# Edge-placement prologue rewritten in half precision: indices split into three parts, one-hot layout with the batch innermost, and block results evacuated by ScalarE

A Trainium2 kernel in raw Bass, reviewed for correctness before it was run.

## The reference

~~~python
import numpy as np
import jax
import jax.numpy as jnp
def _softmax(x, axis=-1):
    return jax.nn.softmax(x, axis=axis)
def _gelu(x):
    return jax.nn.gelu(x, approximate=True)
def _silu(x):
    return jax.nn.silu(x)
def _sigmoid(x):
    return jax.nn.sigmoid(x)
def _layernorm(x, axis=-1, eps=1e-05):
    m = jnp.mean(x, axis=axis, keepdims=True)
    v = jnp.var(x, axis=axis, keepdims=True)
    return (x - m) / jnp.sqrt(v + eps)
def _scatter_add(tgt, idx, src, axis=0):
    return tgt.at[idx].add(src)
def _segment_sum(src, seg, n):
    return jax.ops.segment_sum(src, seg, n)
kernel_name = 'mk_gnn_preln_d1_gnn_r32_bec49b'
def setup_inputs(seed: int=0):
    np.random.seed(seed)
    _w = jnp.asarray
    def _rec_inputs():
        import jax
        import jax.numpy as jnp
        _gk = jax.random.key(seed)
        x = -0.0006008 + 1.001 * jax.random.normal(jax.random.fold_in(_gk, 1), (50000, 256), jnp.float32)
        src = jax.random.randint(jax.random.fold_in(_gk, 2), (50000,), 0, 50000, jnp.int32)
        dst = jax.random.randint(jax.random.fold_in(_gk, 3), (50000,), 0, 50000, jnp.int32)
        _o = jnp.argsort(dst, stable=True)
        src = src[_o]
        dst = dst[_o]
        edge_type_2 = jax.random.randint(jax.random.fold_in(_gk, 12), (50000,), 0, 2, jnp.int32)
        return (x, src, dst, edge_type_2)
    x, src, dst, edge_type_2 = _rec_inputs()
    def _L0_gnn_setup():
        import jax, jax.numpy as jnp
        import numpy as np
        N_NODES = 10000
        N_EDGES = 10000
        D = 256
        D_OUT = 256
        NUM_REL = 2
        key = jax.random.key(seed)
        ks = jax.random.split(key, 16)
        s = 1.0 / np.sqrt(D)
        inp = {}
        inp['feat'] = jax.random.normal(ks[0], (N_NODES, D), dtype=jnp.float32)
        inp['src'] = jax.random.randint(ks[1], (N_EDGES,), 0, N_NODES, dtype=jnp.int32)
        inp['dst'] = jax.random.randint(ks[2], (N_EDGES,), 0, N_NODES, dtype=jnp.int32)
        inp['rel'] = jax.random.randint(ks[3], (N_EDGES,), 0, NUM_REL, dtype=jnp.int32)
        inp['W_rel'] = jax.random.normal(ks[4], (NUM_REL, D, D), dtype=jnp.float32) * s
        inp['b_rel'] = jax.random.normal(ks[5], (NUM_REL, D), dtype=jnp.float32) * s
        inp['W_ih'] = jax.random.normal(ks[6], (4 * D, D), dtype=jnp.float32) * s
        inp['b_ih'] = jax.random.normal(ks[7], (4 * D,), dtype=jnp.float32) * s
        inp['b_hh'] = jax.random.normal(ks[8], (4 * D,), dtype=jnp.float32) * s
        h = D // 2
        inp['W1'] = jax.random.normal(ks[9], (h, D), dtype=jnp.float32) * s
        inp['b1'] = jax.random.normal(ks[10], (h,), dtype=jnp.float32) * s
        inp['W2'] = jax.random.normal(ks[11], (h, h), dtype=jnp.float32) * (1.0 / np.sqrt(h))
        inp['b2'] = jax.random.normal(ks[12], (h,), dtype=jnp.float32) * (1.0 / np.sqrt(h))
        inp['W3'] = jax.random.normal(ks[13], (D_OUT, h), dtype=jnp.float32) * (1.0 / np.sqrt(h))
        inp['b3'] = jax.random.normal(ks[14], (D_OUT,), dtype=jnp.float32) * (1.0 / np.sqrt(h))
        return inp
    _L0_gnn_all = _L0_gnn_setup()
    _L0_gnn_in = {k: v for k, v in _L0_gnn_all.items() if k in ('W_rel', 'b_rel', 'W_ih', 'b_ih', 'b_hh', 'W1', 'b1', 'W2', 'b2', 'W3', 'b3')}
    del _L0_gnn_all
    return {'x': x, 'src': src, 'dst': dst, 'edge_type_2': edge_type_2, 'L0_gnn_W_rel': _L0_gnn_in['W_rel'], 'L0_gnn_b_rel': _L0_gnn_in['b_rel'], 'L0_gnn_W_ih': _L0_gnn_in['W_ih'], 'L0_gnn_b_ih': _L0_gnn_in['b_ih'], 'L0_gnn_b_hh': _L0_gnn_in['b_hh'], 'L0_gnn_W1': _L0_gnn_in['W1'], 'L0_gnn_b1': _L0_gnn_in['b1'], 'L0_gnn_W2': _L0_gnn_in['W2'], 'L0_gnn_b2': _L0_gnn_in['b2'], 'L0_gnn_W3': _L0_gnn_in['W3'], 'L0_gnn_b3': _L0_gnn_in['b3']}
def reference(x, src, dst, edge_type_2, L0_gnn_W_rel, L0_gnn_b_rel, L0_gnn_W_ih, L0_gnn_b_ih, L0_gnn_b_hh, L0_gnn_W1, L0_gnn_b1, L0_gnn_W2, L0_gnn_b2, L0_gnn_W3, L0_gnn_b3):
    import jax
    import jax.numpy as jnp
    def _L0_gnn_ref(feat, src, dst, rel, W_rel, b_rel, W_ih, b_ih, b_hh, W1, b1, W2, b2, W3, b3):
        import jax, jax.numpy as jnp
        import numpy as np
        N_NODES = 10000
        N_EDGES = 10000
        D = 256
        D_OUT = 256
        NUM_REL = 2
        n_nodes = feat.shape[0]
        S = feat[src]
        def edge_nn(x, W, b):
            h = jax.nn.relu(x @ W.T + b)
            return jax.nn.relu(h @ W.T + b)
        msgs = jnp.zeros_like(S)
        for r in range(W_rel.shape[0]):
            msgs = jnp.where((rel == r)[:, None], edge_nn(S, W_rel[r], b_rel[r]), msgs)
        agg = jax.ops.segment_sum(msgs, dst, num_segments=n_nodes)
        gates = agg @ W_ih.T + b_ih + b_hh
        i, f, g, o = jnp.split(gates, 4, axis=-1)
        c = jax.nn.sigmoid(i) * jnp.tanh(g)
        hn = jax.nn.sigmoid(o) * jnp.tanh(c)
        x = jax.nn.relu(hn @ W1.T + b1)
        x = jax.nn.relu(x @ W2.T + b2)
        return x @ W3.T + b3
    h = jnp.maximum(_layernorm(x, axis=-1), 0.0)
    x = x + _L0_gnn_ref(h, src, dst, edge_type_2, L0_gnn_W_rel, L0_gnn_b_rel, L0_gnn_W_ih, L0_gnn_b_ih, L0_gnn_b_hh, L0_gnn_W1, L0_gnn_b1, L0_gnn_W2, L0_gnn_b2, L0_gnn_W3, L0_gnn_b3)
    return x
_drawn_inputs = setup_inputs
def setup_inputs(seed=0):
    import zlib
    import numpy as np
    out = dict(_drawn_inputs(seed))
    spreads = {}
    factors = {'L0_gnn_b_rel': 8.0, 'L0_gnn_b_ih': 8.0, 'L0_gnn_b_hh': 8.0}
    for name, (base, spread) in spreads.items():
        noise = np.random.default_rng([zlib.crc32(name.encode()), seed]).standard_normal(out[name].shape)
        drawn = base * np.exp(spread * noise) if base else spread * noise
        out[name] = jnp.asarray(drawn.astype(out[name].dtype))
    for name, factor in factors.items():
        out[name] = (out[name] * factor).astype(out[name].dtype)
    return out
~~~

## The kernel before

This version passed the check below.

Parts that the change does not touch are left out, as marked.

~~~python
import concourse.bass as bass
from concourse import mybir
from contextlib import ExitStack
F32 = mybir.dt.float32
F32R = mybir.dt.float32r
F16 = mybir.dt.float16
I32 = mybir.dt.int32
ALU = mybir.AluOpType
ACT = mybir.ActivationFunctionType
P = 128
D = 256
KH = D // P
NODES = 50000
EDGES = 50000
NUM_REL = 2
LN_EPS = 1e-5
BLOCKS = 4
ROWS = 125
COLS = EDGES // BLOCKS // ROWS
PAIR = 2 * P
BLOCK_PAIRS = (ROWS * COLS + 2 * (PAIR - 1)) // PAIR
BLOCK_TILES = 2 * BLOCK_PAIRS
BLOCK_SLOTS = BLOCK_PAIRS * PAIR
PAIRS = BLOCKS * BLOCK_PAIRS
TILES = 2 * PAIRS
NPAY = 2
BATCH = 10
BATCHES = COLS // BATCH
SPARE = 65536.0
FAR = 1.0e6
AGG_ROWS = -(-(NODES + PAIR) // P) * P
AGG_PART = AGG_ROWS // P * D
ZERO_REPS = 48
ZERO_W = AGG_PART // ZERO_REPS
assert ZERO_W * ZERO_REPS == AGG_PART
ZERO_DMAS = 6
UNIT = 512
UT = UNIT // P
UNITS = -(-NODES // UNIT)
CHUNKS = 6
WEIGHT_LOADS = 17
CHUNK_ROWS = [0, 512, 768, 128, 640, 896]
RH = D // 2
class At:
    def __init__(self, j, u, unroll):
        self.j, self.u, self.unroll = j, u, unroll
    def __add__(self, off):
        return At(self.j, self.u + off, self.unroll)
    def __sub__(self, off):
        return At(self.j, self.u - off, self.unroll)
# ... lines 51 to 60 left out
def wait_from(eng, sem, value):
    if not isinstance(value, int) or value > 0:
        eng.wait_ge(sem, value)
def run_steps(eng, first, loop_from, loop_to, last, unroll, step):
    for n in range(first, loop_from):
        step(At(0, n, unroll))
# ... lines 67 to 71 left out
def build(nc, x, src, dst, rel, w_rel, b_rel, w_ih, b_ih, b_hh, w1, b1, w2, b2, w3, b3, out):
    ctx = ExitStack()
    with ctx:
        ctx.enter_context(nc.allow_non_contiguous_dma(reason="bias columns, once"))
        def sb(name, shape, dt=F32):
            return ctx.enter_context(nc.sbuf_tensor(name, shape, dt))
        def sem(name):
            return ctx.enter_context(nc.semaphore(name))
        bank = [ctx.enter_context(nc.psum_tensor(f"bank{i}", [P, 512], F32)) for i in range(8)]
        agg = nc.dram_tensor("agg", (AGG_ROWS, D), F32).ap()
        dst_rows = nc.dram_tensor("dst_rows", (TILES, P), F32).ap()
# ... lines 83 to 94 left out
        REL_W = KH * 2 * D
# ... lines 96 to 121 left out
        m_hi = sb("m_hi", [P, 2, 2 * D], F16)
        m_lo = sb("m_lo", [P, 2, 2 * D], F16)
        same = sb("same", [P, 2, 3, P], F16)
        same_before = sb("same_before", [P, 2, 3, P], F16)
        count_tmp = sb("count_tmp", [P, 2, 3, P], F16)
        before = sb("before", [P, 4, 2])
        idx_f = sb("idx_f", [P, 4, 2])
        scatter_idx = sb("scatter_idx", [P, 4, 2], I32)
        summed = sb("summed", [P, 2, 2, D])
        prep_ctx = ExitStack()
        def tmp(name, shape, dt=F32):
            return prep_ctx.enter_context(nc.sbuf_tensor(name, shape, dt))
        upper = tmp("upper", [P, P])
        zeros = tmp("zeros", [P, ZERO_W])
        edge_i = tmp("edge_i", [ROWS, 3, BLOCKS, COLS], I32)
        rel_f = tmp("rel_f", [ROWS, BLOCKS, COLS])
        is_rel = tmp("is_rel", [ROWS, 2, BLOCKS, COLS])
        cum = tmp("cum", [ROWS, 2, BLOCKS, COLS])
        row_total = tmp("row_total", [ROWS, 2 * BLOCKS])
        prefix = tmp("prefix", [P, 4 * BLOCKS])
        slot_a = tmp("slot_a", [ROWS, BLOCKS, COLS])
        slot_b = tmp("slot_b", [ROWS, BLOCKS, COLS])
        slot_i = tmp("slot_i", [ROWS, BLOCKS, COLS], I32)
        tile_i = tmp("tile_i", [ROWS, BLOCKS, COLS], I32)
        tile_f = tmp("tile_f", [ROWS, BLOCKS * COLS])
        lane_f = tmp("lane_f", [ROWS, BLOCKS * COLS])
        pay_f = tmp("pay_f", [ROWS, NPAY, BLOCKS * COLS])
        hot_lane = tmp("hot_lane", [ROWS, 2, BATCH, P])
        hot_is = tmp("hot_is", [ROWS, 2, BATCH, BLOCK_TILES])
        hot_tile = tmp("hot_tile", [ROWS, 2, BATCH, NPAY, BLOCK_TILES])
        dst_mark = tmp("dst_mark", [P, BLOCKS, BLOCK_TILES])
        dst_row_sb = tmp("dst_row_sb", [BLOCK_TILES, BLOCKS, P])
        rel_nat = tmp("rel_nat", [P, NUM_REL, KH, D])
        ih_nat = tmp("ih_nat", [P, CHUNKS, D])
        w1_nat = tmp("w1_nat", [P, D])
        w2_nat = tmp("w2_nat", [P, RH])
        w3_nat = tmp("w3_nat", [P, KH, RH])
        brel_row = tmp("brel_row", [2, NUM_REL * D])
        brel_hi = tmp("brel_hi", [2, NUM_REL * D], F16)
        prep_ctx.close()
        agg_in = sb("agg_in", [P, 2, UT, D])
# ... lines 163 to 171 left out
        hn = sb("hn", [P, 2, UNIT])
        hn_hi = sb("hn_hi", [P, 2, KH, UNIT], F16)
        hn_lo = sb("hn_lo", [P, 2, KH, UNIT], F16)
        x1 = sb("x1", [P, UNIT])
        x1_hi = sb("x1_hi", [P, UNIT], F16)
        x1_lo = sb("x1_lo", [P, UNIT], F16)
        x2 = sb("x2", [P, UNIT])
        x2_hi = sb("x2_hi", [P, UNIT], F16)
        x2_lo = sb("x2_lo", [P, UNIT], F16)
        y = sb("y", [P, 2, UT, D])
        edges_in = sem("edges_in")
        weights_in = sem("weights_in")
        consts = sem("consts")
        zero_tile = sem("zero_tile")
        agg_zeroed = sem("agg_zeroed")
        prep = sem("prep")
        totals_ready = sem("totals_ready")
        prefix_ready = sem("prefix_ready")
        prefix_read = sem("prefix_read")
        hot_is_ready = sem("hot_is_ready")
        hot_src_ready = sem("hot_src_ready")
        hot_dst_ready = sem("hot_dst_ready")
        hot_used = sem("hot_used")
        block_placed = sem("block_placed")
        pair_rel_ready = sem("pair_rel_ready")
        src_slots_ready = sem("src_slots_ready")
        dst_slots_ready = sem("dst_slots_ready")
        dst_turned = sem("dst_turned")
        dst_row_ready = sem("dst_row_ready")
        dst_rows_stored = sem("dst_rows_stored")
        ident_ready = sem("ident_ready")
        w_turned = sem("w_turned")
        w_hi = sem("w_hi")
        w_lo = sem("w_lo")
# ... lines 206 to 275 left out
        GROUPS = weight_groups()
        W_BANK = [bank[4 + g % 4] for g in range(len(GROUPS))]
        def part_view(b, lo, hi, k):
            v = b[:, lo:hi]
            return v.rearrange("p (k o) -> p k o", k=k) if k > 1 else v
        def plain(ap):
            return ap.bitcast(F32) if ap.dtype == F32R else ap
        B_T, B_H, B_M, B_G = (bank[0:2], bank[2:4], bank[4:6], bank[6:8])
        N_T, N_C, N_X, N_Y = (bank[0:2], bank[2:5], bank[5], bank[6:8])
        EDGE_RUN = dict(loop_from=8, loop_to=PAIRS - 8, unroll=4)
        NODE_RUN = dict(loop_from=4, loop_to=UNITS - 4, unroll=2)
        def unit_rows(u):
            return min(u * UNIT, NODES - UNIT) if isinstance(u, int) else u * UNIT
        def unit_view(t, u):
            return t[bass.ds(unit_rows(u), UNIT), :].rearrange("(p t) d -> p t d", t=UT)
        block = ctx.enter_context(nc.Block())
        @block.sync
        def _(sp):
            for i, t in enumerate((src, dst, rel)):
                sp.dma_start(edge_i[:, i, :, :], t.rearrange("(b p c) -> p b c", b=BLOCKS, c=COLS)).then_inc(edges_in, 16)
            for r in range(NUM_REL):
                sp.dma_start(rel_nat[:, r, :, :], w_rel[r, :, :].rearrange("(c p) i -> p c i", p=P)).then_inc(weights_in, 16)
# ... lines 298 to 301 left out
            sp.dma_start(w3_nat[:, :, :], w3.rearrange("(c p) i -> p c i", p=P)).then_inc(weights_in, 16)
            sp.dma_start(brel_row[:, :], b_rel.rearrange("r d -> (r d)").partition_broadcast(2)).then_inc(weights_in, 16)
            sp.dma_start(bih_col[:, :], b_ih.rearrange("(c p) -> p c", p=P)).then_inc(weights_in, 16)
            sp.dma_start(bhh_col[:, :], b_hh.rearrange("(c p) -> p c", p=P)).then_inc(weights_in, 16)
            sp.dma_start(b1_col[:, :], b1.rearrange("(p c) -> p c", c=1)).then_inc(weights_in, 16)
            sp.dma_start(b2_col[:, :], b2.rearrange("(p c) -> p c", c=1)).then_inc(weights_in, 16)
            sp.dma_start(b3_all[:, :], b3.partition_broadcast(P)).then_inc(weights_in, 16)
            sp.wait_ge(dst_row_ready, 1)
            sp.dma_start(dst_rows.rearrange("(b t) p -> t b p", b=BLOCKS), dst_row_sb[:, :, :]).then_inc(dst_rows_stored, 16)
            sp.wait_ge(src_slots_ready, BLOCKS)
            sp.wait_ge(dst_rows_stored, 16)
            def step(at):
                k = at + 6
                if k.within(PAIRS):
                    wait_from(sp, gathered[k.slot(4)], k.turn(4) * 32)
                    sp.dma_start(src_ring[:, k.slot(4), :], src_slot[:, bass.ds(k.n * 2, 2)]).then_inc(src_loaded[k.slot(4)], 16)
                k = at
                if k.within(PAIRS):
                    wait_from(sp, same_ready, k.n - 3)
                    sp.dma_start(dst_ring[:, k.slot(4), :],
                                 dst_rows[bass.ds(k.n * 2, 2), :].rearrange("t p -> (t p)").partition_broadcast(P)
                                 ).then_inc(dst_loaded[k.slot(4)], 16)
            run_steps(sp, -6, last=PAIRS, step=step, **EDGE_RUN)
# ... lines 325 to 341 left out
            for s in range(2):
                sp.wait_ge(stored[s], 16 * len(range(s, UNITS, 2)))
        @block.gpsimd
        def _(pool):
            nc.gpsimd.iota(iotaf[:, :], [[1, P]], base=0, channel_multiplier=0,
                           allow_small_or_imprecise_dtypes=True)
            nc.gpsimd.iota(part_id[:, :], [[1, 1]], base=0, channel_multiplier=1,
                           allow_small_or_imprecise_dtypes=True)
            nc.gpsimd.iota(spare_row[:, :], [[P, 2]], base=NODES, channel_multiplier=1,
                           allow_small_or_imprecise_dtypes=True)
            nc.gpsimd.iota(pair_start[:, :, :], [[0, BLOCKS], [PAIR, BLOCK_PAIRS]], base=0, channel_multiplier=0,
                           allow_small_or_imprecise_dtypes=True)
            nc.gpsimd.memset(ones[:, :], 1.0)
            nc.gpsimd.memset(ones16[:, :], 1.0)
            nc.gpsimd.memset(eps[:, :], LN_EPS).then_inc(consts, 1)
            def times_dst(n, q):
                pool.wait_ge(hot_is_ready, n + 1)
                wait_from(pool, hot_used, n - 1)
                nc.gpsimd.tensor_tensor(hot_tile[:, q, :, 1, :], hot_is[:, q, :, :],
                                        pay_f[:, 1, bass.ds(n * BATCH, BATCH)].unsqueeze(2).to_broadcast(
                                            [ROWS, BATCH, BLOCK_TILES]), ALU.mult).then_inc(hot_dst_ready, 1)
            times_dst(0, 0)
            times_dst(1, 1)
            with pool.Fori(1, BLOCKS * BATCHES // 2) as g:
                for q in range(2):
                    times_dst(g * 2 + q, q)
            def step(at):
                k = at - 4
                if k.within(PAIRS):
                    pool.wait_ge(idx_ready, k.n + 1)
                    pool.wait_ge(summed_ready, k.n + 1)
                    if isinstance(k.n, int) and k.n == 0:
                        pool.wait_ge(agg_zeroed, 16 * ZERO_DMAS)
                    wait_from(pool, scattered, k.n * 32)
                    pool.sem_inc(scatters_cleared, 1)
                    for t in range(2):
                        nc.gpsimd.indirect_dma_start(
                            out=agg[:, :],
                            out_offset=bass.IndirectOffsetOnAxis(ap=scatter_idx[:, k.slot(4), t:t + 1], axis=0),
                            in_=summed[:, k.slot(2), t, :], in_offset=None, compute_op=ALU.add).then_inc(scattered, 16)
                k = at + 4
                if k.within(PAIRS):
# ... lines 384 to 386 left out
                    for t in range(2):
                        nc.gpsimd.indirect_dma_start(
                            out=xg[:, k.slot(4), t, :], out_offset=None, in_=x[:, :],
                            in_offset=bass.IndirectOffsetOnAxis(ap=src_ring[:, k.slot(4), t:t + 1], axis=0)
                        ).then_inc(gathered[k.slot(4)], 16)
            run_steps(pool, -4, last=PAIRS + 4, step=step, **EDGE_RUN)
            pool.wait_ge(weights_in, 16 * WEIGHT_LOADS)
            def node_step(at):
                k = at - 1
                if k.within(UNITS):
                    pool.wait_ge(x_loaded[k.slot(2)], 16 * (k.turn(2) + 1))
                    wait_from(pool, y_ready, k.n - 1)
                    nc.gpsimd.tensor_tensor(xb[:, k.slot(2), :, :], x_in[:, k.slot(2), :, :],
                                            b3_all[:, :].unsqueeze(1).to_broadcast([P, UT, D]), ALU.add).then_inc(xb_ready, 1)
            run_steps(pool, 1, last=UNITS + 1, step=node_step, **NODE_RUN)
        @block.scalar
        def _(act):
            act.wait_ge(zero_tile, 1)
            act.wait_ge(edges_in, 48)
            act.wait_ge(weights_in, 16 * WEIGHT_LOADS)
            agg_z = agg.rearrange("(p r) d -> p (r d)", p=P).rearrange("p (n w) -> p n w", w=ZERO_W)
            per = ZERO_REPS // ZERO_DMAS
            for i in range(ZERO_DMAS):
                act.dma_start(agg_z[:, i * per:(i + 1) * per, :],
                              zeros[:, :].unsqueeze(1).to_broadcast([P, per, ZERO_W])).then_inc(agg_zeroed, 16)
            for g, (_, targets) in enumerate(GROUPS):
                act.wait_ge(w_turned, g + 1)
                for lo, hi, to_hi, _, k in targets:
                    last = nc.scalar.copy(to_hi, part_view(W_BANK[g], lo, hi, k))
                last.then_inc(w_hi, 1)
            act.wait_ge(consts, 1)
            def step(at):
                k = at - 4
                if k.within(PAIRS):
                    act.wait_ge(sum_done, k.n + 1)
                    wait_from(act, scattered, (k.n - 1) * 32)
                    nc.scalar.copy(summed[:, k.slot(2), :, :].rearrange("p t d -> p (t d)"),
                                   B_G[k.slot(2)][:, :]).then_inc(summed_ready, 1)
                k = at
                if k.within(PAIRS):
                    act.wait_ge(s_turned, k.n + 1)
                    nc.scalar.activation(s_hi[:, k.slot(2), :], B_T[k.slot(2)][:, :], ACT.Relu).then_inc(s_hi_ready, 1)
                k = at - 3
                if k.within(PAIRS):
                    act.wait_ge(same_before_ready, k.n + 1)
                    nc.scalar.activation(count_tmp[:, k.slot(2), 0, :], same_before[:, k.slot(2), 0, :], ACT.Copy,
                                         accum_out=before[:, k.slot(4), 0:1])
# ... lines 434 to 436 left out
                if k.within(PAIRS):
                    act.wait_ge(var_ready, k.n + 1)
                    nc.scalar.activation(std[:, k.slot(2), :], mean_var[:, k.slot(4), :, 1], ACT.Sqrt,
                                         bias=eps[:, 0:1]).then_inc(std_ready, 1)
                k = at - 1
                if k.within(PAIRS):
                    act.wait_ge(h_done, k.n + 1)
                    nc.scalar.activation(h_hi[:, k.slot(2), :], B_H[k.slot(2)][:, :], ACT.Relu).then_inc(h_hi_ready, 1)
                k = at + 1
                if k.within(PAIRS):
                    act.wait_ge(shift_ready, k.n + 1)
                    for t in range(2):
                        last = nc.scalar.activation(xn[:, k.slot(2), t, :], xg[:, k.slot(4), t, :], ACT.Identity,
# ... lines 450 to 452 left out
                if k.within(PAIRS):
                    act.wait_ge(m_done, k.n + 1)
                    nc.scalar.activation(m_hi[:, k.slot(2), :], B_M[k.slot(2)][:, :], ACT.Relu).then_inc(m_hi_ready, 1)
            run_steps(act, -2, last=PAIRS + 4, step=step, **EDGE_RUN)
            def gate(k, c):
                half = c // 3
                to, fn = ((g_i, ACT.Sigmoid), (g_g, ACT.Tanh), (g_o, ACT.Sigmoid))[c % 3]
                act.wait_ge(chunk_done, k.n * CHUNKS + c + 1)
                col = CHUNK_ROWS[c] // P
                nc.scalar.activation(to[:, half, :], N_C[c % 3][:, :], fn,
                                     bias=gate_b[:, col:col + 1]).then_inc(gate_ready, 1)
            def tanh_cell(k, half):
                act.wait_ge(cell_ready, k.n * KH + half + 1)
                nc.scalar.activation(tcell[:, half, :], cell[:, half, :], ACT.Tanh).then_inc(tcell_ready, 1)
            def node_step(at):
# ... lines 468 to 472 left out
                if k.within(UNITS):
                    act.wait_ge(x1_done, k.n + 1)
                    nc.scalar.activation(x1[:, :], N_X[:, :], ACT.Relu, bias=b1_col[:, 0:1]).then_inc(x1_f_ready, 1)
                if at.within(UNITS):
                    gate(at, 3)
                k = at + 1
                if k.within(UNITS):
                    act.wait_ge(a_turned, k.n + 1)
                    for h in range(KH):
                        nc.scalar.copy(a_hi[:, k.slot(2), h, :], N_T[h][:, :]).then_inc(a_hi_ready, 1)
                if at.within(UNITS):
                    gate(at, 4)
                k = at - 1
                if k.within(UNITS):
                    act.wait_ge(x2_done, k.n + 1)
                    nc.scalar.activation(x2[:, :], N_X[:, :], ACT.Relu, bias=b2_col[:, 0:1]).then_inc(x2_f_ready, 1)
                if at.within(UNITS):
# ... lines 490 to 493 left out
        def _(dve):
            done = [0]
            def chained(ins):
                done[0] += 1
                ins.then_inc(prep, 1)
                dve.wait_ge(prep, done[0])
            nc.vector.memset(zeros[:, :], 0.0).then_inc(zero_tile, 1)
            dve.wait_ge(consts, 1)
            nc.vector.tensor_scalar(ident[:, :], iotaf[:, :], part_id[:, 0:1], None, ALU.is_equal)
            nc.vector.tensor_scalar(upper[:, :], iotaf[:, :], part_id[:, 0:1], None, ALU.is_gt).then_inc(ident_ready, 1)
            nc.vector.memset(earlier[:, 1, :], 1.0)
            for tile in (0, 2):
                nc.vector.tensor_scalar(earlier[:, tile, :], iotaf[:, :], part_id[:, 0:1], None, ALU.is_lt)
            nc.vector.memset(brel_parts[:, :], 0.0)
            dve.wait_ge(edges_in, 48)
            chained(nc.vector.tensor_copy(rel_f[:, :, :], edge_i[:, 2, :, :]))
            for r in range(NUM_REL):
                last = nc.vector.tensor_scalar(is_rel[:, r, :, :], rel_f[:, :, :], float(r), None, ALU.is_equal)
            chained(last)
            for r in range(NUM_REL):
                for b in range(BLOCKS):
                    last = nc.vector.tensor_tensor_scan(cum[:, r, b, :], is_rel[:, r, b, :], zeros[0:ROWS, 0:COLS], 0.0,
                                                        ALU.add, ALU.add)
            chained(last)
            nc.vector.tensor_copy(row_total[:, :].rearrange("p (r b) -> p r b", r=2), cum[:, :, :, COLS - 1]).then_inc(totals_ready, 1)
            nc.vector.tensor_copy(pay_f[:, 0, :], edge_i[:, 0, :, :].rearrange("p b c -> p (b c)"))
            nc.vector.tensor_scalar(pay_f[:, 1, :], edge_i[:, 1, :, :].rearrange("p b c -> p (b c)"), 1.0, None, ALU.add)
            dve.wait_ge(prefix_ready, 1)
            nc.vector.tensor_copy(prefix[:, :], bank[0][:, 0:4 * BLOCKS]).then_inc(prefix_read, 1)
            dve.wait_ge(prefix_read, 1)
            nc.vector.tensor_tensor(pair_rel[:, :].rearrange("p (b q) -> p b q", b=BLOCKS), pair_start[:, :, :],
                                    prefix[0:1, 2 * BLOCKS:3 * BLOCKS].unsqueeze(2).to_broadcast([1, BLOCKS, BLOCK_PAIRS]),
                                    ALU.is_ge).then_inc(pair_rel_ready, 1)
            for b in range(BLOCKS):
                nc.vector.tensor_scalar(slot_a[:, b, :], cum[:, 0, b, :], prefix[0:ROWS, b:b + 1],
                                        -1.0 - BLOCK_SLOTS, ALU.add, ALU.add)
                last = nc.vector.tensor_scalar(slot_b[:, b, :], cum[:, 1, b, :], prefix[0:ROWS, BLOCKS + b:BLOCKS + b + 1],
                                               -1.0, ALU.add, ALU.mult)
            chained(last)
            nc.vector.tensor_tensor(slot_a[:, :, :], slot_a[:, :, :], is_rel[:, 0, :, :], ALU.mult)
            chained(nc.vector.tensor_tensor(slot_b[:, :, :], slot_b[:, :, :], is_rel[:, 1, :, :], ALU.mult))
            chained(nc.vector.scalar_tensor_tensor(out=slot_i[:, :, :].rearrange("p b c -> p (b c)"),
                                                   in0=slot_a[:, :, :].rearrange("p b c -> p (b c)"),
                                                   scalar=float(BLOCK_SLOTS),
                                                   in1=slot_b[:, :, :].rearrange("p b c -> p (b c)"),
                                                   op0=ALU.add, op1=ALU.add))
            chained(nc.vector.tensor_scalar(tile_i[:, :, :], slot_i[:, :, :], 7, None, ALU.arith_shift_right))
            chained(nc.vector.tensor_copy(tile_f[:, :], tile_i[:, :, :].rearrange("p b c -> p (b c)")))
            chained(nc.vector.tensor_scalar(tile_i[:, :, :], slot_i[:, :, :], P - 1, None, ALU.bitwise_and))
            chained(nc.vector.tensor_copy(lane_f[:, :], tile_i[:, :, :].rearrange("p b c -> p (b c)")))
            for g, (_, targets) in enumerate(GROUPS):
                dve.wait_ge(w_hi, g + 1)
                for lo, hi, to_hi, to_lo, k in targets:
                    last = nc.vector.tensor_tensor(to_lo, part_view(W_BANK[g], lo, hi, k), plain(to_hi), ALU.subtract)
                last.then_inc(w_lo, 1)
            dve.wait_ge(weights_in, 16 * WEIGHT_LOADS)
            nc.vector.tensor_tensor(gate_b[:, :], bih_col[:, :], bhh_col[:, :], ALU.add)
            chained(nc.vector.tensor_copy(brel_hi[:, :], brel_row[:, :]))
            chained(nc.vector.tensor_tensor(brel_parts[0:2, :], brel_row[:, :], brel_hi[:, :], ALU.subtract))
            nc.vector.tensor_copy(brel_parts[0:1, :], brel_hi[0:1, :]).then_inc(bias_ready, 1)
            def wide(ap, width):
                return ap.unsqueeze(2).to_broadcast([ROWS, BATCH, width])
            def is_tile(n, q):
                wait_from(dve, hot_src_ready, n - 1)
                wait_from(dve, hot_dst_ready, n - 1)
                nc.vector.tensor_tensor(hot_is[:, q, :, :],
                                        iotaf[0:ROWS, 0:BLOCK_TILES].unsqueeze(1).to_broadcast([ROWS, BATCH, BLOCK_TILES]),
                                        wide(tile_f[:, bass.ds(n * BATCH, BATCH)], BLOCK_TILES),
                                        ALU.is_equal).then_inc(hot_is_ready, 1)
            def times_src(n, q):
                dve.wait_ge(hot_is_ready, n + 1)
                wait_from(dve, hot_used, n - 1)
                nc.vector.tensor_tensor(hot_tile[:, q, :, 0, :], hot_is[:, q, :, :],
                                        wide(pay_f[:, 0, bass.ds(n * BATCH, BATCH)], BLOCK_TILES), ALU.mult)
                nc.vector.tensor_tensor(hot_lane[:, q, :, :], iotaf[0:ROWS, :].unsqueeze(1).to_broadcast([ROWS, BATCH, P]),
                                        wide(lane_f[:, bass.ds(n * BATCH, BATCH)], P),
                                        ALU.is_equal).then_inc(hot_src_ready, 1)
            is_tile(0, 0)
            for b in range(BLOCKS):
                first = b * BATCHES
                for n in range(first, first + 2):
                    is_tile(n + 1, (n + 1) % 2)
                    times_src(n, n % 2)
                with dve.Fori(first // 2 + 1, first // 2 + BATCHES // 2 - 1) as g:
                    for q in range(2):
                        is_tile(g * 2 + q + 1, (q + 1) % 2)
                        times_src(g * 2 + q, q)
                for n in range(first + BATCHES - 2, first + BATCHES):
                    if n + 1 < BLOCKS * BATCHES:
                        is_tile(n + 1, (n + 1) % 2)
                    times_src(n, n % 2)
                dve.wait_ge(block_placed, b + 1)
                cols = slice(b * BLOCK_TILES, (b + 1) * BLOCK_TILES)
                nc.vector.tensor_copy(src_slot[:, cols], bank[b][:, 0:BLOCK_TILES]).then_inc(src_slots_ready, 1)
                to = bank[b][:, BLOCK_TILES:2 * BLOCK_TILES]
                chained(nc.vector.tensor_scalar(dst_mark[:, b, :], to, 0.0, FAR, ALU.is_equal, ALU.mult))
                nc.vector.scalar_tensor_tensor(out=dst_slot[:, cols], in0=to, scalar=-1.0,
                                               in1=dst_mark[:, b, :], op0=ALU.add, op1=ALU.add).then_inc(dst_slots_ready, 1)
            dve.wait_ge(dst_turned, 1)
            for b in range(BLOCKS):
                last = nc.vector.tensor_copy(dst_row_sb[:, b, :], bank[4][0:BLOCK_TILES, b * P:(b + 1) * P])
            last.then_inc(dst_row_ready, 1)
            dve.wait_ge(dst_slots_ready, BLOCKS)
            def step(at):
                k = at + 2
                if k.within(PAIRS):
                    dve.wait_ge(stats_ready, k.n + 1)
                k = at - 3
                if k.within(PAIRS):
                    dve.wait_ge(m_hi_ready, k.n + 1)
                    nc.vector.scalar_tensor_tensor(out=m_lo[:, k.slot(2), :], in0=B_M[k.slot(2)][:, :], scalar=0.0,
                                                   in1=m_hi[:, k.slot(2), :], op0=ALU.max,
                                                   op1=ALU.subtract).then_inc(m_ready, 1)
                k = at + 2
# ... lines 608 to 612 left out
                if k.within(PAIRS):
                    dve.wait_ge(s_hi_ready, k.n + 1)
                    nc.vector.scalar_tensor_tensor(out=s_lo[:, k.slot(2), :], in0=B_T[k.slot(2)][:, :], scalar=0.0,
                                                   in1=s_hi[:, k.slot(2), :], op0=ALU.max,
                                                   op1=ALU.subtract).then_inc(s_ready, 1)
                k = at - 2
                if k.within(PAIRS):
# ... lines 620 to 624 left out
                    nc.vector.tensor_scalar(same[:, k.slot(2), 1:3, :].rearrange("p a b -> p (a b)"), dst_ring[:, k.slot(4), :],
                                            dst_slot[:, bass.ds(k.n * 2 + 1, 1)], None, ALU.is_equal).then_inc(same_ready, 1)
                k = at - 1
                if k.within(PAIRS):
# ... lines 629 to 637 left out
                if k.within(PAIRS):
                    dve.wait_ge(before_ready, k.n + 1)
                    nc.vector.scalar_tensor_tensor(out=idx_f[:, k.slot(4), :], in0=before[:, k.slot(4), :], scalar=SPARE,
                                                   in1=dst_slot[:, bass.ds(k.n * 2, 2)], op0=ALU.mult,
                                                   op1=ALU.add).then_inc(idx_f_ready, 1)
                k = at + 2
                if k.within(PAIRS):
                    dve.wait_ge(rstd_ready, k.n + 1)
                    nc.vector.scalar_tensor_tensor(out=shift[:, k.slot(2), :], in0=mean_var[:, k.slot(4), :, 0], scalar=-1.0,
                                                   in1=rstd[:, k.slot(2), :], op0=ALU.mult,
                                                   op1=ALU.mult).then_inc(shift_ready, 1)
                k = at + 3
                if k.within(PAIRS):
# ... lines 651 to 655 left out
                if k.within(PAIRS):
                    dve.wait_ge(same_ready, k.n + 1)
                    nc.vector.tensor_tensor(same_before[:, k.slot(2), :, :].rearrange("p a b -> p (a b)"),
                                            same[:, k.slot(2), :, :].rearrange("p a b -> p (a b)"),
                                            earlier[:, :, :].rearrange("p a b -> p (a b)"),
                                            ALU.mult).then_inc(same_before_ready, 1)
                k = at - 3
                if k.within(PAIRS):
# ... lines 664 to 667 left out
            def cell_of(k, half):
                dve.wait_ge(gate_ready, k.n * CHUNKS + half * 3 + 2)
                nc.vector.tensor_tensor(cell[:, half, :], g_i[:, half, :], g_g[:, half, :], ALU.mult).then_inc(cell_ready, 1)
            def hidden(k, half):
                dve.wait_ge(tcell_ready, k.n * KH + half + 1)
                nc.vector.tensor_tensor(hn[:, half, :], g_o[:, half, :], tcell[:, half, :], ALU.mult).then_inc(hn_f_ready, 1)
            def hidden_hi(k, half):
                dve.wait_ge(hn_f_ready, k.n * KH + half + 1)
# ... lines 676 to 731 left out
            run_steps(dve, -1, last=UNITS + 2, step=node_step, **NODE_RUN)
        @block.tensor
        def _(pe):
            pe.wait_ge(ident_ready, 1)
            pe.wait_ge(totals_ready, 1)
            nc.tensor.matmul(bank[0][:, 0:2 * BLOCKS], upper[0:ROWS, :], row_total[:, :], start=True, stop=True)
            nc.tensor.matmul(bank[0][:, 2 * BLOCKS:4 * BLOCKS], ones[0:ROWS, :], row_total[:, :],
                             start=True, stop=True).then_inc(prefix_ready, 1)
            pe.wait_ge(weights_in, 16 * WEIGHT_LOADS)
            for g, (blocks, _) in enumerate(GROUPS):
                wait_from(pe, w_lo, g - 3)
                for i, w in enumerate(blocks):
                    last = nc.tensor.transpose(W_BANK[g][:, i * P:(i + 1) * P], w, ident[:, :])
                last.then_inc(w_turned, 1)
            def place(n, b, q):
                pe.wait_ge(hot_src_ready, n + 1)
                pe.wait_ge(hot_dst_ready, n + 1)
                for c in range(BATCH):
                    last = nc.tensor.matmul(bank[b][:, 0:NPAY * BLOCK_TILES], hot_lane[:, q, c, :],
                                            hot_tile[:, q, c, :, :].rearrange("p n t -> p (n t)"), start=False, stop=False)
                last.then_inc(hot_used, 1)
            def clear(b, start):
                return nc.tensor.matmul(bank[b][:, 0:NPAY * BLOCK_TILES], zeros[:, 0:P],
                                        zeros[:, 0:NPAY * BLOCK_TILES], start=start, stop=not start)
            pe.wait_ge(zero_tile, 1)
            pe.wait_ge(prefix_read, 1)
            for b in range(BLOCKS):
                clear(b, True)
                with pe.Fori(b * BATCHES // 2, (b + 1) * BATCHES // 2) as g:
                    for q in range(2):
                        place(g * 2 + q, b, q)
                clear(b, False).then_inc(block_placed, 1)
            pe.wait_ge(w_lo, len(GROUPS))
            pe.wait_ge(dst_slots_ready, BLOCKS)
            for b in range(BLOCKS):
                last = nc.tensor.transpose(bank[4][0:BLOCK_TILES, b * P:(b + 1) * P],
                                           dst_slot[:, b * BLOCK_TILES:(b + 1) * BLOCK_TILES], ident[:, :])
            last.then_inc(dst_turned, 1)
            pe.wait_ge(bias_ready, 1)
            pe.wait_ge(pair_rel_ready, 1)
            pe.wait_ge(dst_row_ready, 1)
            def products(parts):
                (a_h, a_l), (b_h, b_l) = parts
                return (a_h, b_h), (a_l, b_h), (a_h, b_l)
            def step(at):
                k = at
                if k.within(PAIRS):
                    pe.wait_ge(normed, k.n + 1)
                    for h in range(KH):
                        for t in range(2):
                            c = h * PAIR + t * P
                            last = nc.tensor.transpose(B_T[k.slot(2)][:, c:c + P],
                                                       xn[:, k.slot(2), t, h * P:(h + 1) * P], ident[:, :])
                    last.then_inc(s_turned, 1)
# ... lines 786 to 902 left out
_INS = ['x', 'src', 'dst', 'edge_type_2', 'L0_gnn_W_rel', 'L0_gnn_b_rel', 'L0_gnn_W_ih', 'L0_gnn_b_ih',
        'L0_gnn_b_hh', 'L0_gnn_W1', 'L0_gnn_b1', 'L0_gnn_W2', 'L0_gnn_b2', 'L0_gnn_W3', 'L0_gnn_b3']
def kernel(**inputs):
# ... lines 906 to 911 left out
    for name in _INS:
        a = _np.ascontiguousarray(inputs[name])
        arrays[f"in_{name}"] = a
        args.append(nc.dram_tensor(f"in_{name}", a.shape, _mybir.dt.from_np(a.dtype), kind="ExternalInput").ap())
    args.append(nc.dram_tensor("out_0", (NODES, D), _mybir.dt.float32, kind="ExternalOutput").ap())
# ... lines 917 to 920 left out
~~~

## The change

The prologue sorts edges into slots with one-hot matmuls, and this version moves those one-hots and payloads from fp32 to fp16 so VectorE and TensorE handle them faster. Source and destination indices are split into three fields of at most 11 bits, which fp16 holds exactly, and are joined again after the matmuls with an integer shift, a mask and multiply-adds. The batch becomes the innermost dimension, so the broadcast operands have unit step. ScalarE copies each finished PSUM bank to SBUF as int32, which lets VectorE run through all four blocks without stopping.

~~~diff
--- before.py
+++ after.py
@@ -22,9 +22,12 @@
 BLOCK_TILES = 2 * BLOCK_PAIRS
 BLOCK_SLOTS = BLOCK_PAIRS * PAIR
 PAIRS = BLOCKS * BLOCK_PAIRS
 TILES = 2 * PAIRS
-NPAY = 2
+PARTS = 3
+SRC_LOW, DST_LOW = 5, 10
+DST_HIGH = NODES.bit_length() - DST_LOW
+assert max(NODES.bit_length() - SRC_LOW, SRC_LOW + DST_HIGH, DST_LOW) <= 11
 BATCH = 10
 BATCHES = COLS // BATCH
 SPARE = 65536.0
 FAR = 1.0e6
@@ -142,15 +145,23 @@
         slot_a = tmp("slot_a", [ROWS, BLOCKS, COLS])
         slot_b = tmp("slot_b", [ROWS, BLOCKS, COLS])
         slot_i = tmp("slot_i", [ROWS, BLOCKS, COLS], I32)
         tile_i = tmp("tile_i", [ROWS, BLOCKS, COLS], I32)
-        tile_f = tmp("tile_f", [ROWS, BLOCKS * COLS])
-        lane_f = tmp("lane_f", [ROWS, BLOCKS * COLS])
-        pay_f = tmp("pay_f", [ROWS, NPAY, BLOCKS * COLS])
-        hot_lane = tmp("hot_lane", [ROWS, 2, BATCH, P])
-        hot_is = tmp("hot_is", [ROWS, 2, BATCH, BLOCK_TILES])
-        hot_tile = tmp("hot_tile", [ROWS, 2, BATCH, NPAY, BLOCK_TILES])
-        dst_mark = tmp("dst_mark", [P, BLOCKS, BLOCK_TILES])
+        tile16 = tmp("tile16", [ROWS, BLOCKS * COLS], F16)
+        lane16 = tmp("lane16", [ROWS, BLOCKS * COLS], F16)
+        parts_i = tmp("parts_i", [ROWS, PARTS, BLOCKS * COLS], I32)
+        mixed_i = tmp("mixed_i", [ROWS, 2, BLOCKS * COLS], I32)
+        dst_1 = tmp("dst_1", [ROWS, BLOCKS * COLS], I32)
+        parts16 = tmp("parts16", [ROWS, PARTS, BLOCKS * COLS], F16)
+        iota16 = tmp("iota16", [ROWS, P, BATCH], F16)
+        hot_lane = tmp("hot_lane", [ROWS, 2, P, BATCH], F16)
+        hot_is = tmp("hot_is", [ROWS, 2, BLOCK_TILES, BATCH], F16)
+        hot_tile = tmp("hot_tile", [ROWS, 2, PARTS, BLOCK_TILES, BATCH], F16)
+        placed = tmp("placed", [P, PARTS, BLOCKS * BLOCK_TILES], I32)
+        src_rest = tmp("src_rest", [P, BLOCKS * BLOCK_TILES], I32)
+        dst_high = tmp("dst_high", [P, BLOCKS * BLOCK_TILES], I32)
+        dst_plus = tmp("dst_plus", [P, BLOCKS * BLOCK_TILES])
+        dst_mark = tmp("dst_mark", [P, BLOCKS * BLOCK_TILES])
         dst_row_sb = tmp("dst_row_sb", [BLOCK_TILES, BLOCKS, P])
         rel_nat = tmp("rel_nat", [P, NUM_REL, KH, D])
         ih_nat = tmp("ih_nat", [P, CHUNKS, D])
         w1_nat = tmp("w1_nat", [P, D])
@@ -188,12 +199,14 @@
         totals_ready = sem("totals_ready")
         prefix_ready = sem("prefix_ready")
         prefix_read = sem("prefix_read")
         hot_is_ready = sem("hot_is_ready")
-        hot_src_ready = sem("hot_src_ready")
-        hot_dst_ready = sem("hot_dst_ready")
+        iota_ready = sem("iota_ready")
+        hot_ready = sem("hot_ready")
+        hot_last_ready = sem("hot_last_ready")
         hot_used = sem("hot_used")
         block_placed = sem("block_placed")
+        block_out = sem("block_out")
         pair_rel_ready = sem("pair_rel_ready")
         src_slots_ready = sem("src_slots_ready")
         dst_slots_ready = sem("dst_slots_ready")
         dst_turned = sem("dst_turned")
@@ -307,9 +320,9 @@
             sp.dma_start(b2_col[:, :], b2.rearrange("(p c) -> p c", c=1)).then_inc(weights_in, 16)
             sp.dma_start(b3_all[:, :], b3.partition_broadcast(P)).then_inc(weights_in, 16)
             sp.wait_ge(dst_row_ready, 1)
             sp.dma_start(dst_rows.rearrange("(b t) p -> t b p", b=BLOCKS), dst_row_sb[:, :, :]).then_inc(dst_rows_stored, 16)
-            sp.wait_ge(src_slots_ready, BLOCKS)
+            sp.wait_ge(src_slots_ready, 1)
             sp.wait_ge(dst_rows_stored, 16)
             def step(at):
                 k = at + 6
                 if k.within(PAIRS):
@@ -353,19 +366,19 @@
                            allow_small_or_imprecise_dtypes=True)
             nc.gpsimd.memset(ones[:, :], 1.0)
             nc.gpsimd.memset(ones16[:, :], 1.0)
             nc.gpsimd.memset(eps[:, :], LN_EPS).then_inc(consts, 1)
-            def times_dst(n, q):
+            def times_last_part(n, q):
                 pool.wait_ge(hot_is_ready, n + 1)
                 wait_from(pool, hot_used, n - 1)
-                nc.gpsimd.tensor_tensor(hot_tile[:, q, :, 1, :], hot_is[:, q, :, :],
-                                        pay_f[:, 1, bass.ds(n * BATCH, BATCH)].unsqueeze(2).to_broadcast(
-                                            [ROWS, BATCH, BLOCK_TILES]), ALU.mult).then_inc(hot_dst_ready, 1)
-            times_dst(0, 0)
-            times_dst(1, 1)
+                nc.gpsimd.tensor_tensor(hot_tile[:, q, PARTS - 1, :, :], hot_is[:, q, :, :],
+                                        parts16[:, PARTS - 1, bass.ds(n * BATCH, BATCH)].unsqueeze(1).to_broadcast(
+                                            [ROWS, BLOCK_TILES, BATCH]), ALU.mult).then_inc(hot_last_ready, 1)
+            times_last_part(0, 0)
+            times_last_part(1, 1)
             with pool.Fori(1, BLOCKS * BATCHES // 2) as g:
                 for q in range(2):
-                    times_dst(g * 2 + q, q)
+                    times_last_part(g * 2 + q, q)
             def step(at):
                 k = at - 4
                 if k.within(PAIRS):
                     pool.wait_ge(idx_ready, k.n + 1)
@@ -408,14 +421,19 @@
             per = ZERO_REPS // ZERO_DMAS
             for i in range(ZERO_DMAS):
                 act.dma_start(agg_z[:, i * per:(i + 1) * per, :],
                               zeros[:, :].unsqueeze(1).to_broadcast([P, per, ZERO_W])).then_inc(agg_zeroed, 16)
+            act.wait_ge(consts, 1)
+            nc.scalar.copy(iota16[:, :, :], iotaf[0:ROWS, :].unsqueeze(2).to_broadcast([ROWS, P, BATCH])).then_inc(iota_ready, 1)
             for g, (_, targets) in enumerate(GROUPS):
                 act.wait_ge(w_turned, g + 1)
                 for lo, hi, to_hi, _, k in targets:
                     last = nc.scalar.copy(to_hi, part_view(W_BANK[g], lo, hi, k))
                 last.then_inc(w_hi, 1)
-            act.wait_ge(consts, 1)
+            for b in range(BLOCKS):
+                act.wait_ge(block_placed, b + 1)
+                nc.scalar.copy(placed[:, :, b * BLOCK_TILES:(b + 1) * BLOCK_TILES],
+                               bank[b][:, 0:PARTS * BLOCK_TILES].rearrange("p (n t) -> p n t", n=PARTS)).then_inc(block_out, 1)
             def step(at):
                 k = at - 4
                 if k.within(PAIRS):
                     act.wait_ge(sum_done, k.n + 1)
@@ -515,10 +533,16 @@
                     last = nc.vector.tensor_tensor_scan(cum[:, r, b, :], is_rel[:, r, b, :], zeros[0:ROWS, 0:COLS], 0.0,
                                                         ALU.add, ALU.add)
             chained(last)
             nc.vector.tensor_copy(row_total[:, :].rearrange("p (r b) -> p r b", r=2), cum[:, :, :, COLS - 1]).then_inc(totals_ready, 1)
-            nc.vector.tensor_copy(pay_f[:, 0, :], edge_i[:, 0, :, :].rearrange("p b c -> p (b c)"))
-            nc.vector.tensor_scalar(pay_f[:, 1, :], edge_i[:, 1, :, :].rearrange("p b c -> p (b c)"), 1.0, None, ALU.add)
+            src_i = edge_i[:, 0, :, :].rearrange("p b c -> p (b c)")
+            nc.vector.tensor_scalar(parts_i[:, 0, :], src_i, SRC_LOW, None, ALU.arith_shift_right)
+            nc.vector.tensor_scalar(mixed_i[:, 0, :], src_i, (1 << SRC_LOW) - 1, DST_HIGH, ALU.bitwise_and,
+                                    ALU.logical_shift_left)
+            chained(nc.vector.tensor_scalar(dst_1[:, :], edge_i[:, 1, :, :].rearrange("p b c -> p (b c)"), 1, None, ALU.add))
+            nc.vector.tensor_scalar(parts_i[:, 2, :], dst_1[:, :], (1 << DST_LOW) - 1, None, ALU.bitwise_and)
+            chained(nc.vector.tensor_scalar(mixed_i[:, 1, :], dst_1[:, :], DST_LOW, None, ALU.arith_shift_right))
+            chained(nc.vector.tensor_tensor(parts_i[:, 1, :], mixed_i[:, 0, :], mixed_i[:, 1, :], ALU.add))
             dve.wait_ge(prefix_ready, 1)
             nc.vector.tensor_copy(prefix[:, :], bank[0][:, 0:4 * BLOCKS]).then_inc(prefix_read, 1)
             dve.wait_ge(prefix_read, 1)
             nc.vector.tensor_tensor(pair_rel[:, :].rearrange("p (b q) -> p b q", b=BLOCKS), pair_start[:, :, :],
@@ -537,11 +561,12 @@
                                                    scalar=float(BLOCK_SLOTS),
                                                    in1=slot_b[:, :, :].rearrange("p b c -> p (b c)"),
                                                    op0=ALU.add, op1=ALU.add))
             chained(nc.vector.tensor_scalar(tile_i[:, :, :], slot_i[:, :, :], 7, None, ALU.arith_shift_right))
-            chained(nc.vector.tensor_copy(tile_f[:, :], tile_i[:, :, :].rearrange("p b c -> p (b c)")))
+            chained(nc.vector.tensor_copy(tile16[:, :], tile_i[:, :, :].rearrange("p b c -> p (b c)")))
             chained(nc.vector.tensor_scalar(tile_i[:, :, :], slot_i[:, :, :], P - 1, None, ALU.bitwise_and))
-            chained(nc.vector.tensor_copy(lane_f[:, :], tile_i[:, :, :].rearrange("p b c -> p (b c)")))
+            nc.vector.tensor_copy(parts16[:, :, :], parts_i[:, :, :])
+            chained(nc.vector.tensor_copy(lane16[:, :], tile_i[:, :, :].rearrange("p b c -> p (b c)")))
             for g, (_, targets) in enumerate(GROUPS):
                 dve.wait_ge(w_hi, g + 1)
                 for lo, hi, to_hi, to_lo, k in targets:
                     last = nc.vector.tensor_tensor(to_lo, part_view(W_BANK[g], lo, hi, k), plain(to_hi), ALU.subtract)
@@ -550,51 +575,52 @@
             nc.vector.tensor_tensor(gate_b[:, :], bih_col[:, :], bhh_col[:, :], ALU.add)
             chained(nc.vector.tensor_copy(brel_hi[:, :], brel_row[:, :]))
             chained(nc.vector.tensor_tensor(brel_parts[0:2, :], brel_row[:, :], brel_hi[:, :], ALU.subtract))
             nc.vector.tensor_copy(brel_parts[0:1, :], brel_hi[0:1, :]).then_inc(bias_ready, 1)
-            def wide(ap, width):
-                return ap.unsqueeze(2).to_broadcast([ROWS, BATCH, width])
+            def over(ap, width):
+                return ap.unsqueeze(1).to_broadcast([ROWS, width, BATCH])
             def is_tile(n, q):
-                wait_from(dve, hot_src_ready, n - 1)
-                wait_from(dve, hot_dst_ready, n - 1)
-                nc.vector.tensor_tensor(hot_is[:, q, :, :],
-                                        iotaf[0:ROWS, 0:BLOCK_TILES].unsqueeze(1).to_broadcast([ROWS, BATCH, BLOCK_TILES]),
-                                        wide(tile_f[:, bass.ds(n * BATCH, BATCH)], BLOCK_TILES),
+                wait_from(dve, hot_ready, n - 1)
+                wait_from(dve, hot_last_ready, n - 1)
+                nc.vector.tensor_tensor(hot_is[:, q, :, :], iota16[:, 0:BLOCK_TILES, :],
+                                        over(tile16[:, bass.ds(n * BATCH, BATCH)], BLOCK_TILES),
                                         ALU.is_equal).then_inc(hot_is_ready, 1)
-            def times_src(n, q):
+            def times_parts(n, q):
                 dve.wait_ge(hot_is_ready, n + 1)
                 wait_from(dve, hot_used, n - 1)
-                nc.vector.tensor_tensor(hot_tile[:, q, :, 0, :], hot_is[:, q, :, :],
-                                        wide(pay_f[:, 0, bass.ds(n * BATCH, BATCH)], BLOCK_TILES), ALU.mult)
-                nc.vector.tensor_tensor(hot_lane[:, q, :, :], iotaf[0:ROWS, :].unsqueeze(1).to_broadcast([ROWS, BATCH, P]),
-                                        wide(lane_f[:, bass.ds(n * BATCH, BATCH)], P),
-                                        ALU.is_equal).then_inc(hot_src_ready, 1)
+                for i in range(PARTS - 1):
+                    nc.vector.tensor_tensor(hot_tile[:, q, i, :, :], hot_is[:, q, :, :],
+                                            over(parts16[:, i, bass.ds(n * BATCH, BATCH)], BLOCK_TILES), ALU.mult)
+                nc.vector.tensor_tensor(hot_lane[:, q, :, :], iota16[:, :, :],
+                                        over(lane16[:, bass.ds(n * BATCH, BATCH)], P),
+                                        ALU.is_equal).then_inc(hot_ready, 1)
+            dve.wait_ge(iota_ready, 1)
             is_tile(0, 0)
-            for b in range(BLOCKS):
-                first = b * BATCHES
-                for n in range(first, first + 2):
-                    is_tile(n + 1, (n + 1) % 2)
-                    times_src(n, n % 2)
-                with dve.Fori(first // 2 + 1, first // 2 + BATCHES // 2 - 1) as g:
-                    for q in range(2):
-                        is_tile(g * 2 + q + 1, (q + 1) % 2)
-                        times_src(g * 2 + q, q)
-                for n in range(first + BATCHES - 2, first + BATCHES):
-                    if n + 1 < BLOCKS * BATCHES:
-                        is_tile(n + 1, (n + 1) % 2)
-                    times_src(n, n % 2)
-                dve.wait_ge(block_placed, b + 1)
-                cols = slice(b * BLOCK_TILES, (b + 1) * BLOCK_TILES)
-                nc.vector.tensor_copy(src_slot[:, cols], bank[b][:, 0:BLOCK_TILES]).then_inc(src_slots_ready, 1)
-                to = bank[b][:, BLOCK_TILES:2 * BLOCK_TILES]
-                chained(nc.vector.tensor_scalar(dst_mark[:, b, :], to, 0.0, FAR, ALU.is_equal, ALU.mult))
-                nc.vector.scalar_tensor_tensor(out=dst_slot[:, cols], in0=to, scalar=-1.0,
-                                               in1=dst_mark[:, b, :], op0=ALU.add, op1=ALU.add).then_inc(dst_slots_ready, 1)
+            for n in range(2):
+                is_tile(n + 1, (n + 1) % 2)
+                times_parts(n, n % 2)
+            with dve.Fori(1, BLOCKS * BATCHES // 2 - 1) as g:
+                for q in range(2):
+                    is_tile(g * 2 + q + 1, (q + 1) % 2)
+                    times_parts(g * 2 + q, q)
+            is_tile(BLOCKS * BATCHES - 1, 1)
+            for n in range(BLOCKS * BATCHES - 2, BLOCKS * BATCHES):
+                times_parts(n, n % 2)
+            dve.wait_ge(block_out, BLOCKS)
+            nc.vector.tensor_scalar(src_rest[:, :], placed[:, 1, :], DST_HIGH, None, ALU.arith_shift_right)
+            chained(nc.vector.tensor_scalar(dst_high[:, :], placed[:, 1, :], (1 << DST_HIGH) - 1, None, ALU.bitwise_and))
+            chained(nc.vector.scalar_tensor_tensor(out=dst_plus[:, :], in0=dst_high[:, :], scalar=float(1 << DST_LOW),
+                                                   in1=placed[:, 2, :], op0=ALU.mult, op1=ALU.add))
+            chained(nc.vector.tensor_scalar(dst_mark[:, :], dst_plus[:, :], 0.0, FAR, ALU.is_equal, ALU.mult))
+            nc.vector.scalar_tensor_tensor(out=dst_slot[:, :], in0=dst_plus[:, :], scalar=-1.0,
+                                           in1=dst_mark[:, :], op0=ALU.add, op1=ALU.add).then_inc(dst_slots_ready, 1)
+            nc.vector.scalar_tensor_tensor(out=src_slot[:, :], in0=placed[:, 0, :], scalar=float(1 << SRC_LOW),
+                                           in1=src_rest[:, :], op0=ALU.mult, op1=ALU.add).then_inc(src_slots_ready, 1)
             dve.wait_ge(dst_turned, 1)
             for b in range(BLOCKS):
                 last = nc.vector.tensor_copy(dst_row_sb[:, b, :], bank[4][0:BLOCK_TILES, b * P:(b + 1) * P])
             last.then_inc(dst_row_ready, 1)
-            dve.wait_ge(dst_slots_ready, BLOCKS)
+            dve.wait_ge(dst_slots_ready, 1)
             def step(at):
                 k = at + 2
                 if k.within(PAIRS):
                     dve.wait_ge(stats_ready, k.n + 1)
@@ -743,17 +769,17 @@
                 for i, w in enumerate(blocks):
                     last = nc.tensor.transpose(W_BANK[g][:, i * P:(i + 1) * P], w, ident[:, :])
                 last.then_inc(w_turned, 1)
             def place(n, b, q):
-                pe.wait_ge(hot_src_ready, n + 1)
-                pe.wait_ge(hot_dst_ready, n + 1)
+                pe.wait_ge(hot_ready, n + 1)
+                pe.wait_ge(hot_last_ready, n + 1)
                 for c in range(BATCH):
-                    last = nc.tensor.matmul(bank[b][:, 0:NPAY * BLOCK_TILES], hot_lane[:, q, c, :],
-                                            hot_tile[:, q, c, :, :].rearrange("p n t -> p (n t)"), start=False, stop=False)
+                    last = nc.tensor.matmul(bank[b][:, 0:PARTS * BLOCK_TILES], hot_lane[:, q, :, c],
+                                            hot_tile[:, q, :, :, c].rearrange("p n t -> p (n t)"), start=False, stop=False)
                 last.then_inc(hot_used, 1)
             def clear(b, start):
-                return nc.tensor.matmul(bank[b][:, 0:NPAY * BLOCK_TILES], zeros[:, 0:P],
-                                        zeros[:, 0:NPAY * BLOCK_TILES], start=start, stop=not start)
+                return nc.tensor.matmul(bank[b][:, 0:PARTS * BLOCK_TILES], zeros[:, 0:P],
+                                        zeros[:, 0:PARTS * BLOCK_TILES], start=start, stop=not start)
             pe.wait_ge(zero_tile, 1)
             pe.wait_ge(prefix_read, 1)
             for b in range(BLOCKS):
                 clear(b, True)
@@ -761,9 +787,9 @@
                     for q in range(2):
                         place(g * 2 + q, b, q)
                 clear(b, False).then_inc(block_placed, 1)
             pe.wait_ge(w_lo, len(GROUPS))
-            pe.wait_ge(dst_slots_ready, BLOCKS)
+            pe.wait_ge(dst_slots_ready, 1)
             for b in range(BLOCKS):
                 last = nc.tensor.transpose(bank[4][0:BLOCK_TILES, b * P:(b + 1) * P],
                                            dst_slot[:, b * BLOCK_TILES:(b + 1) * BLOCK_TILES], ident[:, :])
             last.then_inc(dst_turned, 1)
~~~

## The check

The check is the build for the chip, then a run in the instruction-level simulator with its race detector on. The run must end, and the outputs must be finite and agree with the reference within bounds. The ways it can end:

A. it passes
B. a data race: two accesses to the same memory (SBUF, PSUM or DRAM) that nothing orders, a PSUM bank conflict among them
C. a semaphore race: a wait that different increments can meet, or an increment or clear that is not ordered with a wait and can change what the wait sees
D. deadlock or hang: instructions wait on each other for ever, whether the build finds the cycle, the simulator stops, or the run times out
E. NaN or inf turns up in an output or on the way
F. wrong values: finite, but they differ from the reference by more than the check allows
G. a read of memory that was never written or still holds another tile's data, or an access out of bounds
H. the build refuses the kernel: no space, an operand or instruction that the hardware rules do not allow, or a check of the builder such as low-precision accumulation
I. the chip stops the program with an error

## The review, before the run

**Sizes.** `COLS` is 100, `BATCHES` 10, `BLOCK_PAIRS` 50 and `BLOCK_TILES` 100. The matmul writes `PARTS * BLOCK_TILES` = 300 fp32 columns, inside one 512-column bank. The changed temporaries grow from about 42 KB to 48 KB per partition. All prep temporaries come to about 95 KB, so they should fit beside the persistent tensors.

**Numerics.**
- `DST_HIGH` is 6. Part 0 is src>>5, at most 1562.
- Part 1 is (src&31)<<6 plus (dst+1)>>10, at most 1984+48 = 2032.
- Part 2 is at most 1023. All stay below 2048 and are exact in fp16.
- Each slot receives one edge, so the fp32 PSUM sum is exact.
- Decoding inverts this: `placed[:, 1, :]` >>6 gives the low source bits, &63 gives the high destination bits, and the factors 32 and 1024 rejoin them.
- An empty slot yields 0, so `dst_mark` is `FAR` and the source is row 0, as before.

**Layout.** `hot_lane[:, q, :, c]` is [125, 128] with step 10. `hot_tile[:, q, :, :, c]` has strides 1000 and 10, and 100·10 = 1000, so "(n t)" merges. Both placement operands are fp16, and `clear` uses fp32 on both sides. The pool's part is a contiguous region apart from the two VectorE writes.

**VectorE chain.** `parts_i[:, 0]` and `mixed_i[:, 0]` are covered by the `chained` write of `dst_1`, because the engine completes in order. The old `is_rel` loop relied on the same rule. `parts_i[:, 2]` and `mixed_i[:, 1]` are covered likewise. `parts16` is complete once the chained `lane16` copy is, before any `hot_is_ready` increment, so the pool reads it safely.

**One-hot ring, 40 batches.**
- `is_tile` runs for 0, 1, 2, then 3..38 in `Fori(1, 19)`, then 39. `times_parts` runs for 0, 1, then 2..37, then 38 and 39. The pool covers 0, 1, then 2..39.
- Every batch occurs once and its parity matches its slot.
- Rewriting `hot_is[q]` waits for `hot_ready` and `hot_last_ready` ≥ n-1, so both readers of batch n-2 are done.
- Rewriting `hot_tile` or `hot_lane` waits for `hot_used` ≥ n-1, so `place(n-2)` is done.
- PE waits for n+1 on both producers. Each of these semaphores has one incrementing engine.

**PSUM banks 0–3.** PE finishes bank b with `clear(b, False).then_inc(block_placed, 1)`, and ScalarE waits b+1 before copying. PE is then working in another bank. Edge transposes into banks 0 and 1 come after `pe.wait_ge(dst_slots_ready, 1)`. VectorE raises that semaphore only after `dve.wait_ge(block_out, BLOCKS)`, so ScalarE's reads are ordered first.

**Deadlock.** ScalarE writes `iota16` before the weight groups, and VectorE waits `iota_ready` after them. `consts` needs only the pool's opening instructions. ScalarE's block waits depend on PE, VectorE and the pool, none of which needs ScalarE by then. The three visible waits that counted `BLOCKS` slot increments are now 1, matching one increment each.

**Memory reused by node buffers.** SP waits `src_slots_ready` and `dst_row_ready`. Through `block_out` and `block_placed` these follow every PE, pool and ScalarE use of the new temporaries. `dst_row_ready` comes after the `src_slot` instruction in VectorE order, which covers the PE-driven paths. `zeros` keeps its offset and its ordering.

**Least trust.** The integer forms deserve it most. `edge_i[:, 1, :, :]` is added to an integer immediate `1` with `ALU.add`, where other arithmetic immediates are floats. The ALU works in fp32, and 50000 is exact if the immediate is read as the value one. The paired `bitwise_and` and `logical_shift_left` are both raw-bit operations, so they do not mix modes. ScalarE's fp32-to-int32 write into `placed` carries exact integers, so its rounding rule does not matter. The pool's fp16 multiply is elementwise, with no accumulation.

Chances: A 86%, B 3%, C 1%, D 1%, E 1%, F 3%, G 1%, H 4%, I 0%.

Forecast: A

## The result

The version passed the check.

## Why

No run with a part left out is shown. The pass settles the whole version, and the reasons below come from reading the code.

**Exactness in fp16.** `NODES.bit_length()` is 16, so the three fields have 11, 5 + 6 = 11 and 10 bits, which is what `assert max(NODES.bit_length() - SRC_LOW, SRC_LOW + DST_HIGH, DST_LOW) <= 11` demands. The largest values are 1562, 2032 and 1023. `tile16` stays at or below 99 and `lane16` at or below 127. fp16 holds every integer up to 2048, each slot receives at most one edge, and PSUM sums in fp32. Keeping two whole payloads in fp16 would have failed: between 32768 and 65536 its values are 32 apart, so many source rows would have been rounded.

**Decoding.** Part 1 is (src & 31) << 6 plus (dst + 1) >> 10, and the second term is at most 48, below 64. The add therefore cannot carry into the source bits, and `DST_HIGH` undoes it both as shift and as mask. Because of the + 1, an empty slot decodes to 0 and no real destination does. A shift on one side that differed from the other would have given wrong indices.

**The two-slot ring.** There are 40 batches. `is_tile` covers 0 to 2, 3 to 38 in `dve.Fori(1, BLOCKS * BATCHES // 2 - 1)`, then 39. `times_parts` covers 0 and 1, 2 to 37, then 38 and 39. The pool covers 0 and 1, then 2 to 39.

Rewriting `hot_is` waits `n - 1` on `hot_ready` and on `hot_last_ready`, so both multipliers have finished batch n-2. Rewriting `hot_tile` or `hot_lane` waits `n - 1` on `hot_used`, so the matmuls of n-2 are done. Dropping the `hot_last_ready` wait would have let VectorE overwrite `hot_is` under the pool.

**PSUM evacuation moved to ScalarE.** PE raises `block_placed` on the closing `clear(b, False)`, and ScalarE waits `b + 1` before reading bank b. VectorE then waits `dve.wait_ge(block_out, BLOCKS)` before it raises `dst_slots_ready`. PE waits for that before the edge steps reuse banks 0 to 3. With a smaller count on `block_out`, VectorE could have read columns of `placed` before they were written.

**Changed counts.** Slot semaphores are now raised once instead of four times. The visible waits on SP, VectorE and PE became 1. One left at `BLOCKS` would never have been met.

**Constants.** ScalarE's `act.wait_ge(consts, 1)` moved up before `iota16` is built. It still precedes the use of `eps` in the edge steps. VectorE waits `iota_ready` before `is_tile(0, 0)`.

**Not settled.** The bounds and the margin to them are not shown. Lines left out may hold further uses of the changed buffers. No timing is shown, so any gain in speed is not run.

## On a chip

A chip run is not shown. The integer forms are what a simulator pass leaves most open: the immediate `1` with `ALU.add` on int32, the mask and shift in one instruction, and ScalarE's int32 output. For the first, the Trainium skill (DVE: scalar operands, raw-bit mode, write accounting and state across instructions) says that the ALU is fp32 and an immediate is fp32 outside raw-bit mode, which fits the exact range here, but how the builder encodes the Python integer is not shown.

## The review in hindsight

The forecast was right. Three steps decided it: the field maxima 1562, 2032 and 1023 against 2048, the count of all 40 batches across the three loop shapes with each wait tied to batch n-2, and the path from `block_placed` through `block_out` to `dst_slots_ready` for reuse of banks 0 to 3. The memory estimate holds too: the prep temporaries add up to about 95 KB, with the changed ones at about 48 KB.

Two places were closed too lightly. "50000 is exact if the immediate is read as the value one" leaves its condition open, with no line or rule behind it. It was at least named as the place of least trust.

On PSUM, the review counted 300 columns and noted that `clear` uses fp32 on both sides, but did not say why accumulation is right. `clear(b, True)` covers exactly the `PARTS * BLOCK_TILES` columns that `place` adds to with `start=False`. Had it kept the old width of 200, the third part would on a chip have rested on another rule: by the Trainium skill (PSUM — Partial Sum Buffer) a start matmul on trn2 clears the written-bits of the whole bank in the quadrants it writes, so there the first `place` would overwrite those columns instead of adding to old data.

## What to carry to other kernels

When payloads move to a narrower float, bound every field by its largest real value and check that packing and unpacking use the same shift and mask. When a per-block handoff becomes one handoff at the end, recount each semaphore's increments against every wait on it, and find the new chain that orders the last read of a PSUM bank before its reuse. When an accumulated output grows wider, check that the added columns still begin from a cleared state, either zeroed or with their written-bits cleared, and that the output still fits one bank, since the Trainium skill (PSUM — Partial Sum Buffer) limits one matmul output to a bank and warns that wrong accumulation state gives wrong numbers without an error.
